# A change to a kernel

A Trainium2 kernel in raw Bass. Each change is traced through the code before it is run; then its result is given, and at the end why.

## The inputs

From the reference program:

~~~python
kernel_name = 'mk_prb_d1_jaxref_r4_11364c'
_drawn_inputs = setup_inputs
def setup_inputs(seed: int=0):
    np.random.seed(seed)
    _w = jnp.asarray
    def _L0_attn_setup():
        import jax, jax.numpy as jnp
        import numpy as np
        DIM = 256
        HEADS = 16
        HEAD_DIM = DIM // HEADS
        B, S = (4, 1024)
        key = jax.random.key(seed)
        ks = jax.random.split(key, 8)
        sc = 1.0 / np.sqrt(DIM)
        return {'x': jax.random.normal(ks[0], (B, S, DIM), dtype=jnp.float32), 'Wq': jax.random.normal(ks[1], (DIM, DIM), dtype=jnp.float32) * sc, 'Wk': jax.random.normal(ks[2], (DIM, DIM), dtype=jnp.float32) * sc, 'Wv': jax.random.normal(ks[3], (DIM, DIM), dtype=jnp.float32) * sc, 'Wp': jax.random.normal(ks[4], (DIM, DIM), dtype=jnp.float32) * sc, 'bp': jnp.zeros((DIM,), dtype=jnp.float32), 'conv_w': jax.random.normal(ks[5], (DIM, 3), dtype=jnp.float32) * (1.0 / np.sqrt(3.0)), 'conv_b': jnp.zeros((DIM,), dtype=jnp.float32)}
    _L0_attn_in = _L0_attn_setup()
    def _L0_ffn_setup():
        import jax, jax.numpy as jnp
        import numpy as np
        DIM = 256
        HIDDEN = 768
        SCALE = 1.0 / 127.0
        def _dequant(w_int, dtype):
            return w_int.astype(dtype) * jnp.asarray(SCALE, dtype)
        key = jax.random.key(seed)
        k_x, k_g, k_u, k_d = jax.random.split(key, 4)
        x = jax.random.normal(k_x, (4, 512, DIM), dtype=jnp.float32)
        w_gate = jax.random.randint(k_g, (HIDDEN, DIM), -127, 128, dtype=jnp.int32)
        w_up = jax.random.randint(k_u, (HIDDEN, DIM), -127, 128, dtype=jnp.int32)
        w_down = jax.random.randint(k_d, (DIM, HIDDEN), -127, 128, dtype=jnp.int32)
        return {'x': x, 'w_gate': w_gate, 'w_up': w_up, 'w_down': w_down}
    _L0_ffn_in = _L0_ffn_setup()
    _d = {'L0_attn_x': _L0_attn_in['x'], 'L0_attn_Wq': _L0_attn_in['Wq'], 'L0_attn_Wk': _L0_attn_in['Wk'], 'L0_attn_Wv': _L0_attn_in['Wv'], 'L0_attn_Wp': _L0_attn_in['Wp'], 'L0_attn_bp': _L0_attn_in['bp'], 'L0_attn_conv_w': _L0_attn_in['conv_w'], 'L0_attn_conv_b': _L0_attn_in['conv_b'], 'L0_ffn_w_gate': _L0_ffn_in['w_gate'], 'L0_ffn_w_up': _L0_ffn_in['w_up'], 'L0_ffn_w_down': _L0_ffn_in['w_down']}
    _x0 = _d['L0_attn_x']
    _d['L0_attn_x'] = jax.random.normal(jax.random.fold_in(jax.random.key(seed), 1), (8, 1024, 256), dtype=_x0.dtype)
    del _x0
    return _d
def setup_inputs(seed=0):
    import zlib
    import numpy as np
    out = dict(_drawn_inputs(seed))
    spreads = {'L0_attn_bp': (0.0, 2.0), 'L0_attn_conv_b': (0.0, 2.0)}
    factors = {'L0_attn_Wq': 64.0,
     'L0_attn_Wk': 64.0,
     'L0_attn_Wv': 64.0,
     'L0_attn_Wp': 8.0,
     'L0_attn_conv_w': 8.0}
    for name, (base, spread) in spreads.items():
        noise = np.random.default_rng([zlib.crc32(name.encode()), seed]).standard_normal(out[name].shape)
        drawn = base * np.exp(spread * noise) if base else spread * noise
        out[name] = jnp.asarray(drawn.astype(out[name].dtype))
    for name, factor in factors.items():
        out[name] = (out[name] * factor).astype(out[name].dtype)
    return out
~~~

## The kernel

This version passes the check below. Parts that the changes do not touch are left out, as marked.

~~~python
from contextlib import ExitStack
import concourse.bass as bass
from concourse import mybir
ALU = mybir.AluOpType
ACT = mybir.ActivationFunctionType
AX = mybir.AxisListType
F32 = mybir.dt.float32
F16 = mybir.dt.float16
I32 = mybir.dt.int32
P = 128
CHUNK = 512
TILES = CHUNK // P
PAIR = 2 * P
BANK = 512
HEADS = 16
EPS = 1e-5
FFN_SCALE = 1.0 / 127.0
EXPONENT = 0x7F800000
EXACT_INT = 2048.0
X_UP = 2.0 ** 10
W_UP = 2.0 ** 14
# ... lines 22 to 28 stand in the diff
Y_SPLIT = (2, 3)
Y_PROJECT = 4
def build(nc, x, wqT, wkT, wvT, wpT, bp, conv_w, conv_b, wgT, wuT, wdT, out):
    NB, S, D = x.shape
    HID = wgT.shape[1]
    KT = D // P
    J = HID // P
    HPB = HEADS // KT
    HD = D // HEADS
    CB = S // CHUNK
    GROUP = 32
    G = P // GROUP
    AW = P + HPB
    VW = GROUP + 1
    assert CB == 2 and KT == 2 and TILES == 4 and KT * D == BANK and KT * PAIR == BANK
# ... lines 44 to 47 left out
    with ExitStack() as ctx:
# ... lines 49 to 53 left out
        w_raw = {n: sb(f"w{n}_raw", [P, KT, D]) for n in names}
        ffn_raw = {n: sb(f"w{n}_int", [P, HID * D // P], I32) for n in "gud"}
        kv_w = [sb(f"kv_w{h}", [P, KT, 2 * D], F16) for h in "hl"]
        q_w = [sb(f"q_w{h}", [P, KT, D], F16) for h in "hl"]
        p_w = [sb(f"p_w{h}", [P, KT, D], F16) for h in "hl"]
        g_w = [sb(f"g_w{h}", [P, KT, HID], F16) for h in "hl"]
        u_w = [sb(f"u_w{h}", [P, KT, HID], F16) for h in "hl"]
# ... lines 61 to 63 left out
        cw = sb("cw", [P, KT, 3])
        cb = sb("cb", [P, KT])
# ... lines 66 to 68 left out
        half = sb("half", [P, TILES])
        GROUPS = [["k", "v", "q"], ["g", "u"], ["d", "cw", "cb", "p"]]
# ... lines 71 to 87 left out
        x_in = sb("x_in", [P, CB, TILES, D])
        bn_raw = sb("bn_raw", [P, CB, TILES, 6])
        ln_tmp = sb("ln_tmp", [P, 5, TILES])
        neg_mean = sb("neg_mean", [P, CB, TILES])
        var_eps = sb("var_eps", [P, CB, TILES])
        rstd = sb("rstd", [P, CB, TILES])
        xn = sb("xn", [P, TILES, D])
        xb = sb("xb", [P, CB, TILES, D])
        xT = sb("xT", [P, CB, KT, CHUNK + 2])
        xn_h = sb("xn_h", [P, TILES, D], F16)
        xn_l = sb("xn_l", [P, TILES, D], F16)
        xh = sb("xh", [P, CB, TILES, KT, P], F16)
        xl = sb("xl", [P, CB, TILES, KT, P], F16)
# ... lines 101 to 104 left out
        k_sb = sb("k_sb", [P, TILES, D])
        v_sb = sb("v_sb", [P, TILES, KT * G, VW])
        q_neg = sb("q_neg", [P, KT, CHUNK])
        q_exp = sb("q_exp", [P, KT, CHUNK])
        q_relu = sb("q_relu", [P, KT, CHUNK])
        q_sb = sb("q_sb", [P, CB, KT, CHUNK])
# ... lines 111 to 115 left out
        attn = sb("attn", [P, TILES, D])
        local = sb("local", [P, KT, S])
        y = sb("y", [P, KT, CHUNK])
        yh = sb("yh", [P, KT, CHUNK], F16)
        yl = sb("yl", [P, KT, CHUNK], F16)
        act_g = sb("act_g", [P, 2, CHUNK])
        hid = sb("hid", [P, 2, CHUNK])
        hh = sb("hh", [P, J, CHUNK], F16)
        hl = sb("hl", [P, J, CHUNK], F16)
        res = sb("res", [P, CB, TILES, D])
        out_sb = sb("out_sb", [P, CB, TILES, D])
        ps = ctx.enter_context(nc.psum_tensor("ps", [P, 8, BANK], F32))
        def gate_bank(j):
            return 2 * ((j + 1) % 2)
        STATE = 6
# ... lines 131 to 134 left out
        FIRST_TURNED = [6, 5]
# ... lines 136 to 155 left out
        k_hi, v_hi, kv_lo, q_hi, q_lo = sem("k_hi"), sem("v_hi"), sem("kv_lo"), sem("q_hi"), sem("q_lo")
        p_hi, p_lo, d_hi, d_lo = sem("p_hi"), sem("p_lo"), sem("d_hi"), sem("d_lo")
        gate_up_hi, gate_up_lo = sem("gate_up_hi"), sem("gate_up_lo")
        gate_up_seen, down_seen = sem("gate_up_wide_seen"), sem("down_wide_seen")
        taps_made = sem("taps_made")
# ... lines 161 to 168 left out
        bias_in, sums_due, norms_due = sem("bias_loaded"), sem("sums_due"), sem("norms_due")
# ... lines 170 to 173 left out
        xh_turned, xl_turned, xT_ready = sem("xh_turned"), sem("xl_turned"), sem("xT_ready")
# ... lines 175 to 177 left out
        q_done, q_parts, q_ready = sem("q_done"), sem("q_parts"), sem("q_ready")
# ... lines 179 to 185 left out
        mid_tap, left_tap, conv_done = sem("mid_tap"), sem("left_tap"), sem("conv_done")
# ... lines 187 to 198 left out
        def _(sp):
            def load_weights(n, w, raw):
                sp.dma_start(raw, w.rearrange("(k p) n -> p k n", p=P)).then_inc(w_in[n], 16)
            def ffn_rows(n, w):
                return ffn_raw[n][:, :].rearrange("p (k n) -> p k n", n=w.shape[1])
            def turn(b, c, pairs, slot):
                for tokens, channels, ready, turned in pairs:
                    sp.wait_ge(ready, at(b, c, 2, 0))
                    sp.sem_inc(turns_due, 1)
                    sp.dma_start_transpose(slot(channels).rearrange("p i k t -> p (i k) t"),
                                           tokens[:, :, :].rearrange("p i d -> p (i d)")).then_inc(turned, 16)
            def turn_x(b, c):
                turn(b, c, [(xn_h, xh, xn_h_ready, xh_turned), (xn_l, xl, xn_l_ready, xl_turned)],
                     lambda channels: channels[:, c, :, :, :])
            sp.dma_start(x_in[:, 0, 0:2, :], x_v[0][:, 0:2, :]).then_inc(first_x[0], 16)
            load_weights("q", wqT, w_raw["q"][:, :, :])
# ... lines 215 to 218 left out
            load_weights("p", wpT, w_raw["p"][:, :, :])
# ... lines 220 to 223 left out
            def fill_bias(c):
                sp.dma_start(xb[:, c, :, :],
                             bp_sb[:, :].unsqueeze(1).broadcast_to([P, TILES, D])).then_inc(xb_filled[c], 16)
# ... lines 227 to 232 left out
            def store_pair(b, c, p):
                tiles = slice(2 * p, 2 * p + 2)
                sp.wait_ge(out_ready, at(b, c, 2, p + 1))
                sp.dma_start(out_v[b * CB + c][:, tiles, :], out_sb[:, c, tiles, :]).then_inc(out_stored[c], 16)
            def step(b, c, attend, ahead):
                if not (isinstance(b, int) and b == NB - 1):
                    sp.wait_ge(xn_ready, at(b, c, 2, 2))
                    if isinstance(b, int) and b == 0 and c == 0:
# ... lines 241 to 244 left out
                if attend:
                    store(b - 1, c)
                if not (isinstance(b, int) and b == NB - 1):
# ... lines 248 to 257 left out
        def _(pool):
            def add_x(b, c):
                pool.wait_ge(xb_filled[c], b * 16 + 16)
                pool.sem_inc(sums_due, 1)
                pool.dma_start(xb[:, c, :, :], x_v[CB * b + c], accum_op=ALU.add).then_inc(xb_summed[c], 16)
            def normalise(c, i):
                return nc.gpsimd.tensor_scalar(xn[:, i, :], x_in[:, c, i, :], neg_mean[:, c, i:i + 1],
                                               rstd[:, c, i:i + 1], ALU.add, ALU.mult)
            def layernorm(b, c):
                pool.wait_ge(ln_ready, at(b, c, 1, 1))
                nc.gpsimd.tensor_tensor(rstd[:, c, :], var_eps[:, c, :], half[:, :], ALU.pow).then_inc(rstd_ready, 1)
# ... lines 269 to 276 stand in the diff
                for i in range(TILES):
                    ins = normalise(c, i)
                    if i % 2 == 1:
                        ins.then_inc(xn_ready, 1)
            def put_xT(b, c):
                pool.wait_ge(xh_turned, at(b, c, 16, 0))
                pool.wait_ge(xl_turned, at(b, c, 16, 0))
                if isinstance(b, int) and b == 0:
                    pool.wait_ge(first_xl, 1)
                else:
                    pool.wait_ge(conv_done, at(b, c, KT, -KT))
                if c == 1:
                    nc.gpsimd.tensor_tensor(xT[:, 0, :, CHUNK + 1:CHUNK + 2], xh[:, 1, 0, :, 0:1],
# ... lines 290 to 299 stand in the diff
            nc.gpsimd.memset(head_mask[:, :], 1.0).then_inc(consts, 1)
            nc.gpsimd.memset(v_sb[:, :, :, GROUP:VW], 1.0).then_inc(ones_made, 1)
            nc.gpsimd.memset(xT[:, 0, :, 0:1], 0.0).then_inc(ones_made, 1)
            nc.gpsimd.memset(xT[:, 1, :, CHUNK + 1:CHUNK + 2], 0.0).then_inc(ones_made, 1)
            pool.wait_ge(consts, 4)
            nc.gpsimd.affine_select(out=ident[:, :], in_=ident[:, :], compare_op=ALU.not_equal, fill=1.0,
                                    base=0, pattern=[[-1, P]], channel_multiplier=1).then_inc(consts, 1)
# ... lines 307 to 314 left out
            pool.wait_ge(rstd_ready, 1)
            normalise(0, 2).then_inc(xn_ready, 1)
            normalise(0, 3).then_inc(xn_ready, 1)
            pool.wait_ge(first_xh, 1)
            nc.gpsimd.tensor_tensor(xl[:, 0, :, :, :], xT[:, 0, :, 1:1 + CHUNK].rearrange("p k (i t) -> p i k t", i=TILES),
                                    xh[:, 0, :, :, :], ALU.subtract).then_inc(first_xl, 1)
            def first_keys(p):
# ... lines 322 to 327 stand in the diff
            first_keys(0)
            def step(b, c, attend, ahead):
                if ahead:
# ... lines 331 to 336 stand in the diff
                            nc.gpsimd.tensor_tensor(xn_l[:, tiles, :], xn[:, tiles, :], xn_h[:, tiles, :],
                                                    ALU.subtract).then_inc(xn_l_ready, 1)
                        pool.wait_ge(scaled[2], 1)
                        pool.sem_inc(norms_due, 1)
                        nc.gpsimd.tensor_scalar(d_w[0][:, D_BY_ACT:J, :],
                                                ffn_raw["d"][:, D_BY_ACT * D:J * D].rearrange("p (k n) -> p k n", n=D),
# ... lines 343 to 358 stand in the diff
                    pool.wait_ge(tap_scaled, side * KT + k + 1)
                    pool.wait_ge(before, at(NB - 1, 1, KT, k + 1))
                    here = local[:, k, CHUNK:S]
                    nc.gpsimd.tensor_tensor(here, here, tap_part[side][:, k, :], ALU.add).then_inc(done, 1)
            for p in range(2):
                cols = slice(p * PAIR, (p + 1) * PAIR)
                pool.wait_ge(yh_ready, at(NB - 1, 0, 2, p + 1))
                nc.gpsimd.tensor_tensor(yl[:, :, cols], y[:, :, cols], yh[:, :, cols],
                                        ALU.subtract).then_inc(yl_ready, 1)
        @block.scalar
        def _(act):
            def x_high(b, c, pairs=(0, 1)):
                for p in pairs:
                    act.wait_ge(xn_ready, at(b, c, 2, p + 1))
                    if p == 0 and not (isinstance(b, int) and b == 0):
                        act.wait_ge(xh_turned, at(b, c, 16, -16))
                    tiles = slice(2 * p, 2 * p + 2)
                    nc.scalar.activation(xn_h[:, tiles, :], xn[:, tiles, :], ACT.Copy).then_inc(xn_h_ready, 1)
            act.dma_start(x_in[:, 0, 2:TILES, :], x_v[0][:, 2:TILES, :]).then_inc(first_x[1], 16)
            for n, w in (("k", wkT), ("v", wvT)):
                act.dma_start(w_raw[n][:, :, :], w.rearrange("(k p) n -> p k n", p=P)).then_inc(w_in[n], 16)
            nc.scalar.preload_act_table(ACT.Exp)
            def high(dst, src, name, done):
                g = [name in names for names in GROUPS].index(True)
                act.wait_ge(scaled[g], 1)
                nc.scalar.activation(dst, src, ACT.Copy, scale=col(scale_up, name)).then_inc(done, 1)
            for p in range(2):
                act.wait_ge(first_turned, p + 1)
                nc.scalar.activation(xT[:, 0, :, 1 + p * PAIR:1 + (p + 1) * PAIR], halves(FIRST_TURNED[p]),
                                     ACT.Copy).then_inc(first_xT, 1)
            act.wait_ge(first_xT, 2)
            nc.scalar.activation(xh[:, 0, :, :, :], xT[:, 0, :, 1:1 + CHUNK].rearrange("p k (i t) -> p i k t", i=TILES),
# ... lines 391 to 400 stand in the diff
                if side == 0 and k == 0:
                    act.wait_ge(k_ready, NB * CB * 2)
                nc.scalar.activation(tap_part[side][:, k, :], xT[:, 1, k, 2 * side:2 * side + CHUNK], ACT.Copy,
                                     scale=cw[:, k, 2 * side:2 * side + 1]).then_inc(tap_scaled, 1)
            def y_high(b, c, p):
                cols = slice(p * PAIR, (p + 1) * PAIR)
                act.wait_ge(y_ready, at(b, c, 2, p + 1))
                nc.scalar.activation(yh[:, :, cols], y[:, :, cols], ACT.Copy).then_inc(yh_ready, 1)
            def step(b, c, attend, ahead):
                past = not (isinstance(b, int) and b == 0 and c == 0)
                def key_parts(p):
                    bank = 2 * p
                    act.wait_ge(kv_done, at(b, c, 2, p + 1))
                    if past:
                        act.wait_ge(k_ready, at(b, c - 1, 2, p + 1))
                    nc.scalar.activation(k_neg[:, p, :, :], ps[:, bank:bank + 2, 0:D], ACT.Relu,
                                         scale=k_flip if past else -1.0 / X_UP).then_inc(k_flipped, 1)
                    nc.scalar.activation(k_relu[:, p, :, :], ps[:, bank:bank + 2, 0:D], ACT.Relu,
                                         scale=k_down if past else 1.0 / X_UP)
                    if not past and p == 0:
                        high(q_w[0][:, :, :], w_raw["q"][:, :, :], "q", q_hi)
                    if past:
                        act.wait_ge(acc_done, at(b, c - 1, 2, p + 1))
                    elif p == 0:
                        act.wait_ge(ones_made, 3)
                    for i in range(2):
                        ins = nc.scalar.activation(v_sb[:, 2 * p + i, :, 0:GROUP],
# ... lines 428 to 433 stand in the diff
                def query_parts():
                    act.wait_ge(q_done, at(b, c, 1, 1))
                    if past:
                        act.wait_ge(q_ready, at(b, c - 1, 1, 1))
                    bank = 0 if past else FIRST_Q
                    nc.scalar.activation(q_neg[:, :, :], ps[:, bank:bank + 2, :], ACT.Relu,
                                         scale=q_flip).then_inc(q_flipped, 1)
                    act.wait_ge(q_flipped, at(b, c, 1, 1))
                    nc.scalar.activation(q_exp[:, :, :], q_neg[:, :, :], ACT.Exp, scale=-1.0).then_inc(q_parts, 1)
                def silu(j):
                    act.wait_ge(gu_done, at(b, c, J, j + 1))
                    if past or j >= 2:
                        act.wait_ge(hid_ready, at(b, c, J, j - 1))
                    nc.scalar.activation(act_g[:, j % 2, :], ps[:, gate_bank(j), :], ACT.Silu,
                                         scale=silu_in).then_inc(silu_ready, 1)
                def hidden_high(j):
                    act.wait_ge(hid_ready, at(b, c, J, j + 1))
                    if past and j == 0:
                        act.wait_ge(down_done, at(b, c - 1, 2, 2))
# ... lines 453 to 481 stand in the diff
                        y_high(b - 1, c, 1)
                    if past and ahead and j == (X_SPLIT if attend else FIRST_X_SPLIT):
                        x_high(*((b, 1) if c == 0 else (b + 1, 0)))
                    if not ahead and j == 4:
                        for k in range(KT):
                            middle_tap(b, c, k)
# ... lines 488 to 490 left out
                hidden_high(J - 1)
                if ahead:
                    nc.scalar.preload_act_table(ACT.Exp)
                    if not past:
                        query_parts()
                        nc.scalar.activation(q_relu[:, :, :], ps[:, FIRST_Q:FIRST_Q + 2, :], ACT.Relu,
# ... lines 497 to 505 left out
        def _(dve):
            def stats(b, c):
                first = isinstance(b, int) and b == 0 and c == 0
                if not first:
                    dve.wait_ge(x_loaded[c], (b + c) * 16)
                for i in range(TILES):
# ... lines 512 to 516 left out
                dve.wait_ge(bn_seen, at(b, c, TILES, TILES))
                nc.vector.tensor_tensor(apart, even[:, :, 1], odd[:, :, 1], ALU.subtract)
                nc.vector.tensor_tensor(spread, even[:, :, 2], odd[:, :, 2], ALU.add)
                nc.vector.tensor_tensor(total, even[:, :, 1], odd[:, :, 1], ALU.add).then_inc(bn_merged, 1)
                dve.wait_ge(bn_merged, at(b, c, 1, 1))
                nc.vector.tensor_scalar(neg_mean[:, c, :], total, -0.5, None, ALU.mult)
                nc.vector.scalar_tensor_tensor(out=square, in0=apart, scalar=0.25, in1=apart, op0=ALU.mult,
                                               op1=ALU.mult).then_inc(bn_squared, 1)
                dve.wait_ge(bn_squared, at(b, c, 1, 1))
                nc.vector.scalar_tensor_tensor(out=var, in0=spread, scalar=1.0 / D, in1=square, op0=ALU.mult,
                                               op1=ALU.add).then_inc(bn_var, 1)
                dve.wait_ge(bn_var, at(b, c, 1, 1))
                nc.vector.tensor_scalar(var_eps[:, c, :], var, EPS, X_UP ** -2,
                                        ALU.add, ALU.mult).then_inc(ln_ready, 1)
            def x_low(b, c, p):
# ... lines 532 to 534 left out
                tiles = slice(2 * p, 2 * p + 2)
# ... lines 536 to 538 left out
            def scale_op(ins):
                ops[0] += 1
                ins.then_inc(small_op, 1)
                dve.wait_ge(small_op, ops[0])
            def across(g):
# ... lines 544 to 547 left out
                nc.vector.tensor_scalar(spread[0:n, 0:n], ident[0:n, 0:n], group_max[0:n, :], None,
                                        ALU.mult).then_inc(max_spread[g], 1)
            def powers(g):
# ... lines 551 to 557 left out
                scale_op(nc.vector.tensor_scalar(up, up, W_UP, None, ALU.mult))
# ... lines 559 to 562 left out
            def weight_maximum(n):
                dve.wait_ge(w_in[n], 16)
                if n in w_raw:
                    maximum(n, w_raw[n][:, :, :], AX.XY)
                else:
                    maximum(n, ffn_raw[n][:, :], AX.X)
            def low(dst, src, name, hi, halved, n, done):
                dve.wait_ge(halved, n)
                nc.vector.scalar_tensor_tensor(out=dst, in0=src, scalar=col(scale_up, name), in1=hi, op0=ALU.mult,
                                               op1=ALU.subtract).then_inc(done, 1)
            def ffn_blocks(n, k):
                return ffn_raw[n][:, :].rearrange("p (k n) -> p k n", k=k)
            def gate_up_high(n, w, src):
                nc.vector.tensor_scalar(w, src, col(scale_up, n), None, ALU.mult).then_inc(gate_up_hi, 1)
            def feature_scales(n, flip, down):
                nc.vector.tensor_scalar(flip, col(power, n), -1.0 / (X_UP * W_UP), None, ALU.mult)
                return nc.vector.tensor_scalar(down, col(power, n), 1.0 / (X_UP * W_UP), None, ALU.mult)
# ... lines 580 to 582 left out
            for i in range(2):
                ins = nc.vector.tensor_scalar(xn[:, i, :], x_in[:, 0, i, :], neg_mean[:, 0, i:i + 1],
                                              rstd[:, 0, i:i + 1], ALU.add, ALU.mult)
            ins.then_inc(first_normed, 1)
# ... lines 587 to 596 left out
            def gate_up_scales():
                powers(1)
                nc.vector.tensor_scalar(silu_in, col(power, "g"), FFN_SCALE / (X_UP * W_UP), None, ALU.mult)
                nc.vector.tensor_scalar(h_mul, col(scale_up, "g"), H_DOWN / W_UP, None, ALU.mult).then_inc(scaled[1], 1)
                scale_op(nc.vector.tensor_scalar(wide[:, 0:2], group(over_all, 1), EXACT_INT, None, ALU.is_gt))
                nc.vector.tensor_reduce(gate_up_wide[:, :], wide[:, 0:2], AX.X, ALU.max).then_inc(gate_up_seen, 1)
            def gate_up_low_halves():
                dve.wait_ge(gate_up_seen, 1)
                with dve.If(dve.value_load(gate_up_wide[0:1, 0:1].bitcast(I32))):
                    for n, w in (("g", g_w), ("u", u_w)):
                        low(w[1][:, :, :], ffn_blocks(n, KT), n, w[0][:, :, :], gate_up_hi, 3, gate_up_lo)
# ... lines 608 to 612 left out
            def down_scales():
                powers(2)
                scale_op(nc.vector.scalar_tensor_tensor(out=part_d, in0=col(power, "g"),
                                                        scalar=FFN_SCALE ** 2 / (H_DOWN * X_UP * W_UP * W_UP),
                                                        in1=col(power, "u"), op0=ALU.mult, op1=ALU.mult))
                nc.vector.tensor_scalar(wide[:, 2:3], col(over_all, "d"), EXACT_INT, None,
                                        ALU.is_gt).then_inc(down_seen, 1)
                nc.vector.tensor_tensor(f_down, part_d, col(power, "d"), ALU.mult).then_inc(scaled[2], 1)
# ... lines 621 to 627 left out
            def attention_scales():
# ... lines 629 to 636 left out
                nc.vector.tensor_tensor(cb[:, :], cb_raw[:, :], y_up.broadcast_to([P, KT]), ALU.mult).then_inc(taps_made, 1)
                nc.vector.scalar_tensor_tensor(out=cw[:, :, :], in0=cw_raw[:, :, :], scalar=1.0 / X_UP,
                                               in1=y_up.unsqueeze(2).broadcast_to([P, KT, 3]), op0=ALU.mult,
                                               op1=ALU.mult).then_inc(taps_made, 1)
# ... lines 641 to 644 left out
            def normalise(b, c, p, banks):
# ... lines 646 to 655 left out
                nc.vector.tensor_tensor(
# ... lines 657 to 659 left out
                    ALU.mult).then_inc(attn_ready, 1)
            def put_y(b, c, p, banks):
                cols = slice(p * PAIR, (p + 1) * PAIR)
# ... lines 663 to 665 left out
                if not (isinstance(b, int) and b == 0 and c == 0):
                    dve.wait_ge(yl_ready, at(b, c, 2, p - 1))
                    dve.wait_ge(wp_done, at(b, c, 2, p - 1))
                nc.vector.scalar_tensor_tensor(out=y[:, :, cols], in0=halves(banks[p]), scalar=attn_to_y,
                                               in1=local[:, :, c * CHUNK + p * PAIR:c * CHUNK + (p + 1) * PAIR],
                                               op0=ALU.mult, op1=ALU.add).then_inc(y_ready, 1)
            def y_low(b, c, p):
                cols = slice(p * PAIR, (p + 1) * PAIR)
                dve.wait_ge(yh_ready, at(b, c, 2, p + 1))
                nc.vector.tensor_tensor(yl[:, :, cols], y[:, :, cols], yh[:, :, cols],
                                        ALU.subtract).then_inc(yl_ready, 1)
            def output(b, c, p, banks):
                dve.wait_ge(wp_done, at(b, c, 2, p + 1))
                dve.wait_ge(res_ready, at(b, c, 2, p + 1))
                if not (isinstance(b, int) and b == 0):
                    dve.wait_ge(out_stored[c], b * 16)
                nc.vector.scalar_tensor_tensor(out=out_sb[:, c, 2 * p:2 * p + 2, :], in0=halves(banks[p]),
                                               scalar=y_down, in1=res[:, c, 2 * p:2 * p + 2, :],
                                               op0=ALU.mult, op1=ALU.add).then_inc(out_ready, 1)
            def last_output(banks):
# ... lines 686 to 688 left out
                for i in range(2):
                    nc.vector.scalar_tensor_tensor(out=out_sb[:, 1, 2 + i, :], in0=ps[:, banks[1], i * D:(i + 1) * D],
                                                   scalar=y_down, in1=res[:, 1, 2 + i, :],
                                                   op0=ALU.mult, op1=ALU.add).then_inc(out_ready, 1)
            def tap(b, c, k, side):
                done, before = (left_tap, mid_tap) if side == 0 else (conv_done, left_tap)
                dve.wait_ge(before, at(b, c, KT, k + 1))
                here = local[:, k, c * CHUNK:(c + 1) * CHUNK]
                nc.vector.scalar_tensor_tensor(out=here, in0=xT[:, c, k, side:side + CHUNK],
                                               scalar=cw[:, k, side:side + 1], in1=here,
                                               op0=ALU.mult, op1=ALU.add).then_inc(done, 1)
            def step(b, c, attend, ahead):
                past = not (isinstance(b, int) and b == 0 and c == 0)
                nb, ncx = (b, 1) if c == 0 else (b + 1, 0)
                if past:
                    pb, pc = (b, 0) if c == 1 else (b - 1, 1)
                def put_k(p):
                    dve.wait_ge(k_parts, at(b, c, 2, p + 1))
                    if past:
                        dve.wait_ge(acc_done, at(b, c - 1, 2, p + 1))
                    nc.vector.tensor_tensor(k_sb[:, 2 * p:2 * p + 2, :], k_exp[:, p, :, :], k_relu[:, p, :, :],
                                            ALU.add).then_inc(k_ready, 1)
                def relu_q():
                    dve.wait_ge(q_flipped, at(b, c, 1, 1))
                    if past:
                        dve.wait_ge(q_ready, at(b, c - 1, 1, 1))
                    bank = 0 if past else FIRST_Q
                    nc.vector.tensor_scalar(q_relu[:, :, :], ps[:, bank:bank + 2, :], q_down, 0.0, ALU.mult,
                                            ALU.max).then_inc(q_read, 1)
                def put_q():
                    dve.wait_ge(q_parts, at(b, c, 1, 1))
                    dve.wait_ge(q_read, at(b, c, 1, 1))
                    nc.vector.tensor_tensor(q_sb[:, c, :, :], q_exp[:, :, :], q_relu[:, :, :],
                                            ALU.add).then_inc(q_ready, 1)
                def put_state():
# ... lines 724 to 728 left out
                    if isinstance(b, int) and b == 0:
                        dve.wait_ge(consts, 7)
                    dve.wait_ge(acc_kept, at(b, c, 1, 0))
                    nc.vector.tensor_tensor(whole_acc[:, :, :], first_acc[:, :, :], acc, ALU.add).then_inc(acc_kept, 1)
                    dve.wait_ge(acc_kept, at(b, c, 1, 1))
                    nc.vector.tensor_tensor(
# ... lines 735 to 737 left out
                        .broadcast_to([P, KT, G, GROUP]), ALU.mult)
                    nc.vector.tensor_tensor(state[:, :, P:AW],
                                            whole_acc[:, :, GROUP:VW].broadcast_to([P, KT, HPB]),
                                            head_mask[:, 0:P:HD].unsqueeze(1).broadcast_to([P, KT, HPB]),
                                            ALU.mult).then_inc(state_ready, 1)
                def hidden(j):
                    dve.wait_ge(silu_ready, at(b, c, J, j + 1))
                    if past or j >= 2:
                        dve.wait_ge(hl_ready, at(b, c, J, j - 1))
                    nc.vector.scalar_tensor_tensor(out=hid[:, j % 2, :], in0=act_g[:, j % 2, :], scalar=h_mul,
                                                   in1=ps[:, gate_bank(j) + 1, :], op0=ALU.mult,
                                                   op1=ALU.mult).then_inc(hid_ready, 1)
                def hidden_low(j):
                    dve.wait_ge(hh_ready, at(b, c, J, j + 1))
                    nc.vector.tensor_tensor(hl[:, j, :], hid[:, j % 2, :], hh[:, j, :],
                                            ALU.subtract).then_inc(hl_ready, 1)
                def put_res(p, banks):
                    dve.wait_ge(down_done, at(b, c, 2, p + 1))
                    dve.wait_ge(xb_summed[c], b * 16 + 16)
                    if attend:
                        dve.wait_ge(out_ready, at(b - 1, c, 2, p + 1))
                    nc.vector.scalar_tensor_tensor(out=res[:, c, 2 * p:2 * p + 2, :], in0=halves(banks[p]),
                                                   scalar=f_down, in1=xb[:, c, 2 * p:2 * p + 2, :],
                                                   op0=ALU.mult, op1=ALU.add).then_inc(res_ready, 1)
                if not past:
                    gate_up_scales()
# ... lines 764 to 772 stand in the diff
                    hidden(2)
# ... lines 774 to 783 stand in the diff
                    hidden_low(5)
                    down_low_half()
                    attention_scales()
                    low(kv_w[1][:, :, 0:D], w_raw["k"][:, :, :], "k", kv_w[0][:, :, 0:D], k_hi, 1, kv_lo)
                    low(kv_w[1][:, :, D:2 * D], w_raw["v"][:, :, :], "v", kv_w[0][:, :, D:2 * D], v_hi, 1, kv_lo)
                    put_res(0, DOWN)
                    put_res(1, DOWN)
# ... lines 791 to 795 left out
                if attend:
# ... lines 797 to 799 left out
                if not attend:
# ... lines 801 to 804 left out
                if attend:
# ... lines 806 to 809 left out
                if ahead:
                    for j in range(J):
                        hidden(j)
                        if j == 0:
                            put_q()
                        if j >= 1:
                            hidden_low(j - 1)
                        if attend and j == Y_SPLIT[0]:
                            y_low(b - 1, c, 0)
                        if attend and j == Y_SPLIT[1]:
                            y_low(b - 1, c, 1)
                        if j == (X_SPLIT if attend else FIRST_X_SPLIT):
                            x_low(nb, ncx, 0)
                            x_low(nb, ncx, 1)
                        if j == 4 and not attend:
                            projection_scales()
                    hidden_low(J - 1)
                    put_state()
                    if attend:
                        output(b - 1, c, 0, WP)
                        output(b - 1, c, 1, WP)
                    if not attend:
                        low(p_w[1][:, :, :], w_raw["p"][:, :, :], "p", p_w[0][:, :, :], p_hi, 1, p_lo)
                    put_res(0, DOWN)
                    put_res(1, DOWN)
                else:
                    hidden(0)
                    y_low(b - 1, c, 0)
                    hidden(1)
                    hidden_low(0)
                    y_low(b - 1, c, 1)
                    put_state()
                    hidden(2)
                    hidden_low(1)
                    output(b - 1, c, 0, WP)
                    hidden(3)
                    output(b - 1, c, 1, WP)
                    hidden_low(2)
                    put_q()
                    hidden(4)
                    hidden_low(3)
                    normalise(b, 0, 0, LAST_QKV[0])
                    hidden(5)
                    normalise(b, 0, 1, LAST_QKV[0])
                    put_y(b, 0, 0, LAST_YT[0])
                    hidden_low(4)
                    put_y(b, 0, 1, LAST_YT[0])
                    hidden_low(5)
# ... lines 858 to 871 left out
        def _(pe):
            def tiles_of(bank):
                return ps[:, bank, :].rearrange("p (i t) -> p i t", i=TILES)
            TERMS = [(0, 0), (1, 0), (0, 1)]
            def three(dst, stat, mov):
                for n, (s, m) in enumerate(TERMS):
                    for k in range(KT):
                        ins = nc.tensor.matmul(dst, stat(s, k), mov(m, k), start=(n == 0 and k == 0),
                                               stop=(n == len(TERMS) - 1 and k == KT - 1))
                return ins
# ... lines 882 to 896 left out
            def turn_first(p):
# ... lines 898 to 901 left out
                for i in range(2):
                    for k in range(KT):
                        ins = nc.tensor.transpose(ps[:, FIRST_TURNED[p], k * PAIR + i * P:k * PAIR + (i + 1) * P],
                                                  xn[:, 2 * p + i, k * P:(k + 1) * P], ident[:, :])
                ins.then_inc(first_turned, 1)
            def project_first(p, i, n):
# ... lines 908 to 910 left out
                for k in range(KT):
                    ins = nc.tensor.matmul(ps[:, t, half * D:(half + 1) * D], xT[:, 0, k, 1 + t * P:1 + (t + 1) * P],
                                           w_raw[n][:, k, :], start=(k == 0), stop=(k == KT - 1))
                if (i, n) == (1, "v"):
                    ins.then_inc(kv_done, 1)
# ... lines 916 to 918 left out
            def query(b, c, p, banks):
                if p == 0:
                    pe.wait_ge(state_ready, b + 1)
                    pe.wait_ge(q_ready, at(b, c, 1, 1))
                for i in (2 * p, 2 * p + 1):
                    for k in range(KT):
                        ins = nc.tensor.matmul(ps[:, banks[p] + i % 2, k * AW:(k + 1) * AW], q_sb[:, c, k, i * P:(i + 1) * P],
                                               state[:, k, :], start=True, stop=True)
                ins.then_inc(qkv_done, 1)
            def transpose_attn(b, c, p, banks):
                pe.wait_ge(attn_ready, at(b, c, 2, p + 1))
                for i in range(2):
                    for k in range(KT):
                        ins = nc.tensor.transpose(ps[:, banks[p], k * PAIR + i * P:k * PAIR + (i + 1) * P],
                                                  attn[:, 2 * p + i, k * P:(k + 1) * P], ident[:, :])
                ins.then_inc(yT_done, 1)
            def project_y(b, c, p, banks):
                pe.wait_ge(yl_ready, at(b, c, 2, p + 1))
                for i in range(2):
                    t = slice((2 * p + i) * P, (2 * p + i + 1) * P)
                    ins = three(ps[:, banks[p], i * D:(i + 1) * D], lambda s, k: (yh, yl)[s][:, k, t],
                                lambda m, k: p_w[m][:, k, :])
                ins.then_inc(wp_done, 1)
            def step(b, c, attend, ahead):
                zero = isinstance(b, int) and b == 0
                past = not (zero and c == 0)
                x2 = [xh, xl]
                def project_kv(p):
# ... lines 947 to 954 left out
                    for n, (s, m) in enumerate(TERMS):
                        if n == 1:
                            pe.wait_ge(xl_turned, at(b, c, 16, 0))
                        elif n == 2 and zero:
                            pe.wait_ge(kv_lo, 2)
                        for i in range(2):
                            for k in range(KT):
                                ins = nc.tensor.matmul(ps[:, 2 * p + i, :], x2[s][:, c, 2 * p + i, k, :], kv_w[m][:, k, :],
                                                       start=(n == 0 and k == 0),
                                                       stop=(n == len(TERMS) - 1 and k == KT - 1))
                    ins.then_inc(kv_done, 1)
                def accumulate(p):
                    pe.wait_ge(k_ready, at(b, c, 2, p + 1))
                    pe.wait_ge(v_ready, at(b, c, 2, p + 1))
                    if p == 0 and past:
                        pe.wait_ge(acc_kept, at(b, c, 1, 0))
                    if p == 0 and attend:
                        pe.wait_ge(attn_ready, at(b - 1, c, 2, 2))
                    for i in (2 * p, 2 * p + 1):
                        for k in range(KT):
                            for g in range(G):
                                rows = slice(g * GROUP, (g + 1) * GROUP)
                                ins = nc.tensor.matmul(ps[rows, STATE, k * VW:(k + 1) * VW],
                                                       k_sb[:, i, k * P + g * GROUP:k * P + (g + 1) * GROUP],
                                                       v_sb[:, i, k * G + g, :], start=(i == 0 and k == 0),
                                                       stop=(i == TILES - 1), skip_group_check=True,
                                                       tile_position=(0, g * GROUP))
                    ins.then_inc(acc_done, 1)
                def project_q():
                    if past:
# ... lines 985 to 989 left out
                    bank = 0 if past else FIRST_Q
                    for m in range(KT):
                        ins = three(tiles_of(bank + m), lambda s, k: q_w[s][:, k, m * P:(m + 1) * P],
                                    lambda s, k: x2[s][:, c, :, k, :])
                    ins.then_inc(q_done, 1)
                def gate_up(j):
                    if j == 0:
                        pe.wait_ge(v_ready, at(b, c, 2, 2))
                    elif j == 1 and not past:
                        pe.wait_ge(v_ready, 1)
                    elif j == 1:
                        pe.wait_ge(q_read, at(b, c, 1, 1))
                    else:
                        pe.wait_ge(hid_ready, at(b, c, J, j - 1))
                    for n, w in enumerate((g_w, u_w)):
                        dst = tiles_of(gate_bank(j) + n)
                        cols = slice(j * P, (j + 1) * P)
                        for k in range(KT):
                            nc.tensor.matmul(dst, w[0][:, k, cols], xh[:, c, :, k, :], start=(k == 0), stop=False)
                    with pe.If(is_wide["gate_up"]):
                        pe.wait_ge(gate_up_lo, 2)
                        for n, w in enumerate((g_w, u_w)):
                            for k in range(KT):
                                nc.tensor.matmul(tiles_of(gate_bank(j) + n), w[1][:, k, j * P:(j + 1) * P],
                                                 xh[:, c, :, k, :], start=False, stop=False)
                    for n, w in enumerate((g_w, u_w)):
                        for k in range(KT):
                            ins = nc.tensor.matmul(tiles_of(gate_bank(j) + n), w[0][:, k, j * P:(j + 1) * P],
                                                   xl[:, c, :, k, :], start=False, stop=(k == KT - 1))
                    ins.then_inc(gu_done, 1)
                def down(p, banks):
                    def both(h, w, j, start=False, stop=False):
                        for i in range(2):
                            t = slice((2 * p + i) * P, (2 * p + i + 1) * P)
                            ins = nc.tensor.matmul(ps[:, banks[p], i * D:(i + 1) * D], h[:, j, t], w[:, j, :],
                                                   start=start and i == 0, stop=stop, skip_group_check=True)
                        return ins
# ... lines 1027 to 1043 left out
                    for j in range(J - 2, J):
                        ins = low_half(j)
                    ins.then_inc(down_done, 1)
                if not past:
# ... lines 1048 to 1061 left out
                    is_wide["gate_up"] = pe.value_load(gate_up_wide[0:1, 0:1].bitcast(I32))
                    pe.wait_ge(gate_up_hi, 3)
                    gate_up(0)
                    gate_up(1)
                    gate_up(2)
                    accumulate(0)
                    gate_up(3)
                    turn_maxima(2)
# ... lines 1070 to 1078 stand in the diff
                    down(1, DOWN)
                    return
                project_kv(0)
                if attend:
                    pe.wait_ge(res_ready, at(b, c - 1, 2, 2))
                    pe.wait_ge(acc_kept, at(b, c, 1, 0))
                    query(b - 1, c, 0, QKV)
# ... lines 1086 to 1089 left out
                if attend:
# ... lines 1091 to 1093 left out
                gate_up(0)
                gate_up(1)
                if isinstance(b, int) and b == 1 and c == 0:
                    pe.wait_ge(p_hi, 1)
                    pe.wait_ge(p_lo, 1)
                if ahead:
                    for j in range(2, J):
                        gate_up(j)
                        if attend and j == Y_PROJECT:
                            project_y(b - 1, c, 0, WP)
                    if attend:
# ... lines 1105 to 1107 left out
                    if past and not attend:
                        pe.wait_ge(res_ready, at(b, c - 1, 2, 2))
                    down(1, DOWN)
                else:
                    first, second = 0, 1
                    gate_up(2)
                    project_y(b - 1, c, 0, WP)
                    gate_up(3)
                    project_y(b - 1, c, 1, WP)
                    gate_up(4)
# ... lines 1118 to 1120 left out
                    gate_up(5)
# ... lines 1122 to 1157 left out
~~~

## The check

Each version is built for the chip and then run in the instruction-level simulator with its race detector on. The run must end, and the outputs must be finite and agree with the reference within bounds. A version can fail by a data race, a semaphore race, a deadlock, NaN or inf, wrong values, a read of memory that it has not written, or a refusal by the build. The simulator fills memory that was never written with NaN and refuses most reads of bytes that still belong to an earlier tile.

## Change 1, to the kernel above

~~~diff
--- before.py
+++ after.py
@@ -22,7 +22,6 @@
 H_DOWN = 2.0 ** -20
 TINY = 2.0 ** -96
 WARM_UP = 18
-D_SPLIT = 3
 D_BY_ACT = 4
 X_SPLIT = 4
 FIRST_X_SPLIT = 3
@@ -269,8 +268,6 @@
                 pool.wait_ge(rstd_ready, at(b, c, 1, 1))
                 if isinstance(b, int) and b == 0:
                     pool.wait_ge(first_turned, 2)
-                    if c == 1:
-                        first_keys(1)
                 else:
                     pool.wait_ge(xn_l_ready, at(b, c, 2, -2))
                 pool.sem_inc(norms_due, 1)
@@ -290,10 +287,8 @@
                                             xl[:, 1, 0, :, 0:1], ALU.add)
                     nc.gpsimd.tensor_tensor(xT[:, 1, :, 0:1], xh[:, 0, TILES - 1, :, P - 1:P],
                                             xl[:, 0, TILES - 1, :, P - 1:P], ALU.add)
-                for i in range(TILES):
-                    ins = nc.gpsimd.tensor_tensor(xT[:, c, :, 1 + i * P:1 + (i + 1) * P], xh[:, c, i, :, :],
-                                                  xl[:, c, i, :, :], ALU.add)
-                ins.then_inc(xT_ready, 1)
+                nc.gpsimd.tensor_tensor(xT[:, c, :, 1:1 + CHUNK].rearrange("p k (i t) -> p i k t", i=TILES),
+                                        xh[:, c, :, :, :], xl[:, c, :, :, :], ALU.add).then_inc(xT_ready, 1)
             nc.gpsimd.memset(half[:, :], -0.5).then_inc(consts, 1)
             nc.gpsimd.memset(ones[:, :], 1.0).then_inc(consts, 1)
             nc.gpsimd.memset(ident[:, :], 0.0).then_inc(consts, 1)
@@ -322,6 +317,13 @@
                 pool.wait_ge(k_parts, p + 1)
                 nc.gpsimd.tensor_tensor(k_sb[:, 2 * p:2 * p + 2, :], k_exp[:, p, :, :], k_relu[:, p, :, :],
                                         ALU.add).then_inc(k_ready, 1)
+            def first_middle_taps():
+                pool.wait_ge(taps_made, 2)
+                pool.sem_inc(norms_due, 1)
+                pool.wait_ge(xT_ready, 1)
+                for k in range(KT):
+                    nc.gpsimd.tensor_scalar(local[:, k, 0:CHUNK], xT[:, 0, k, 1:1 + CHUNK], cw[:, k, 1:2],
+                                            cb[:, k:k + 1], ALU.mult, ALU.add).then_inc(mid_tap, 1)
             pool.wait_ge(gate_up_seen, 1)
             pool.sem_inc(norms_due, 1)
             pool.wait_ge(gate_up_hi, 3)
@@ -331,6 +333,7 @@
                     nb, ncx = (b, 1) if c == 0 else (b + 1, 0)
                     layernorm(nb, ncx)
                     if isinstance(b, int) and b == 0 and c == 0:
+                        first_keys(1)
                         for p in range(2):
                             pool.wait_ge(xn_h_ready, p + 1)
                             tiles = slice(2 * p, 2 * p + 2)
@@ -343,16 +346,16 @@
                                                 col(scale_up, "d"), None, ALU.mult).then_inc(d_hi, 1)
                         add_x(0, 0)
                     add_x(nb, ncx)
+                    if isinstance(b, int) and b == 0 and c == 0:
+                        pool.wait_ge(kv_lo, 2)
                     put_xT(nb, ncx)
                 if isinstance(b, int) and b == 0 and c == 0:
+                    first_middle_taps()
+                    pool.wait_ge(left_tap, KT)
                     pool.wait_ge(q_parts, 1)
                     pool.wait_ge(q_read, 1)
-                    for k in range(KT):
-                        for p in range(2):
-                            cols = slice(p * PAIR, (p + 1) * PAIR)
-                            ins = nc.gpsimd.tensor_tensor(q_sb[:, 0, k, cols], q_exp[:, k, cols], q_relu[:, k, cols],
-                                                          ALU.add)
-                    ins.then_inc(q_ready, 1)
+                    nc.gpsimd.tensor_tensor(q_sb[:, 0, :, :], q_exp[:, :, :], q_relu[:, :, :],
+                                            ALU.add).then_inc(q_ready, 1)
             run(pool, step)
             for side, done, before in ((0, left_tap, mid_tap), (1, conv_done, left_tap)):
                 for k in range(KT):
@@ -391,10 +394,10 @@
                                  ACT.Copy).then_inc(first_xh, 1)
             def middle_tap(b, c, k):
                 if k == 0:
-                    if not (isinstance(b, int) and b == 0):
+                    if isinstance(b, int) and b == 0:
+                        act.wait_ge(taps_made, 2)
+                    else:
                         act.wait_ge(y_ready, at(b - 1, c, 2, 2))
-                    elif c == 0:
-                        act.wait_ge(taps_made, 2)
                 nc.scalar.activation(local[:, k, c * CHUNK:(c + 1) * CHUNK], xT[:, c, k, 1:1 + CHUNK],
                                      ACT.Identity, scale=cw[:, k, 1:2], bias=cb[:, k:k + 1]).then_inc(mid_tap, 1)
             def outer_tap(side, k):
@@ -428,6 +431,8 @@
                                                    ps[:, bank + i, D:2 * D].rearrange("p (g n) -> p g n", n=GROUP),
                                                    ACT.Copy, scale=1.0 if past else col(scale_up, "v"))
                     ins.then_inc(v_ready, 1)
+                    if not past and p == 1:
+                        high(u_w[0][:, 0, :], ffn_raw["u"][:, 0:HID], "u", gate_up_hi)
                     act.wait_ge(k_flipped, at(b, c, 2, p + 1))
                     nc.scalar.activation(k_exp[:, p, :, :], k_neg[:, p, :, :], ACT.Exp,
                                          scale=-1.0).then_inc(k_parts, 1)
@@ -453,29 +458,36 @@
                     nc.scalar.activation(hh[:, j, :], hid[:, j % 2, :], ACT.Copy).then_inc(hh_ready, 1)
                 if past:
                     act.wait_ge(xT_ready, at(b, c, 1, 0))
-                    for k in range(KT):
-                        middle_tap(*((b, 0) if c == 1 else (b - 1, 1)), k)
+                    if not (isinstance(b, int) and b == 0):
+                        for k in range(KT):
+                            middle_tap(*((b, 0) if c == 1 else (b - 1, 1)), k)
                 key_parts(0)
                 key_parts(1)
                 if past:
                     query_parts()
-                else:
-                    high(u_w[0][:, 0, :], ffn_raw["u"][:, 0:HID], "u", gate_up_hi)
                 nc.scalar.preload_act_table(ACT.Silu)
                 for j in range(J):
                     silu(j)
-                    if j == 2 and past and not attend:
-                        high(p_w[0][:, :, :], w_raw["p"][:, :, :], "p", p_hi)
-                    if j >= 1:
-                        hidden_high(j - 1)
-                    if j == 0 and not past:
+                    if past:
+                        if j == 2 and not attend:
+                            high(p_w[0][:, :, :], w_raw["p"][:, :, :], "p", p_hi)
+                        if j >= 1:
+                            hidden_high(j - 1)
+                    elif j == 0:
                         high(kv_w[0][:, :, D:2 * D], w_raw["v"][:, :, :], "v", v_hi)
+                    elif j == 1:
+                        hidden_high(0)
+                        x_high(0, 1, (0,))
+                    elif j == 2:
+                        x_high(0, 1, (1,))
+                        hidden_high(1)
                         high(kv_w[0][:, :, 0:D], w_raw["k"][:, :, :], "k", k_hi)
-                    if j in (0, 1) and not past:
-                        x_high(0, 1, (j,))
-                    if j == D_SPLIT and not past:
+                    elif j == 4:
                         high(d_w[0][:, 0:D_BY_ACT, :],
                              ffn_raw["d"][:, 0:D_BY_ACT * D].rearrange("p (k n) -> p k n", n=D), "d", d_hi)
+                        hidden_high(3)
+                    else:
+                        hidden_high(j - 1)
                     if attend and j == (Y_SPLIT[0] if ahead else 0):
                         y_high(b - 1, c, 0)
                     if attend and j == (Y_SPLIT[1] if ahead else 1):
@@ -764,9 +776,9 @@
                     gate_up_high("g", g_w[0][:, :, :], ffn_blocks("g", KT))
                     gate_up_high("u", u_w[0][:, 1, :], ffn_raw["u"][:, HID:2 * HID])
                     stats(nb, ncx)
+                    gate_up_low_halves()
                     hidden(0)
                     weight_maximum("d")
-                    gate_up_low_halves()
                     hidden(1)
                     late_maxima()
                     hidden_low(0)
@@ -774,10 +786,10 @@
                     across(2)
                     hidden_low(1)
                     hidden(3)
+                    down_scales()
+                    hidden_low(2)
+                    hidden(4)
                     put_state()
-                    hidden_low(2)
-                    down_scales()
-                    hidden(4)
                     hidden_low(3)
                     hidden(5)
                     hidden_low(4)
@@ -1070,9 +1082,9 @@
                     accumulate(1)
                     spread_maxima(2)
                     gate_up(4)
+                    gate_up(5)
                     pe.wait_ge(down_seen, 1)
                     is_wide["down"] = pe.value_load(wide[0:1, 2:3].bitcast(I32))
-                    gate_up(5)
                     pe.wait_ge(hid_ready, J - 1)
                     pe.wait_ge(d_hi, 2)
                     down(0, DOWN)
~~~

### Trace

1. Hunks in order.
   - `D_SPLIT` is dropped.
   - Pool `layernorm(0,1)` loses `first_keys(1)`, which moves behind it.
   - The body of `put_xT` becomes one op on `xT[:, c, :, 1:513]`.
   - `first_middle_taps` is new. It touches `local[:, k, 0:512]`, `mid_tap`, `norms_due`, `taps_made` and `xT_ready`.
   - Pool step (0,0) gains `kv_lo >= 2` before `put_xT` and `left_tap >= 2` before the query sum, which becomes one op.
   - ACT `middle_tap` waits on `taps_made` for all b == 0 and is skipped for chunk (0,0).
   - ACT issues `high(u)` inside `key_parts(1)`, and its first-step loop is reordered.
   - DVE moves `gate_up_low_halves`, `down_scales` and `put_state`.
   - PE issues `gate_up(5)` before the `down_seen` load.

2. Does the name `D_SPLIT` survive? Its only printed use, `if j == D_SPLIT and not past`, is removed in the same diff.

3. Does the moved `first_keys(1)` lose cover for the `xn` rewrite? `layernorm(0,1)` still has `pool.wait_ge(first_turned, 2)`, so both PE transposes have finished with `xn`. `k_sb[:, 2:4]` is read only by `accumulate(1)`, which waits `k_ready >= 2`. `first_keys(1)` waits `k_parts >= 2` and supplies it.

4. Can `high(u)` inside `key_parts(1)` form a loop? It waits `scaled[1]`, set by DVE `gate_up_scales()`, the first printed call of DVE's first step. Pool waits `gate_up_hi >= 3` before `first_keys(0)`. The three increments are DVE g, DVE u second half and ACT u first half. ACT reaches its share after `kv_done >= 2` and `v_ready`, neither of which needs Pool's `k_ready`. PE's printed `accumulate(0)` comes only after `gate_up(2)`. PE lines 1048 to 1061 are left out. No loop shows.

5. `gate_up_low_halves()` now precedes `hidden(0)`. The wide branch waits `gate_up_hi >= 3`, met as above. The FFN integers are within ±127, below `EXACT_INT` 2048, so the branch is not taken. If taken, PE's `gate_up_lo` wait in `gate_up(0)` would be served before DVE blocks on `silu_ready`.

6. First-step pipeline by hand.
   - ACT: silu0, v, silu1, hh0, x_high p0, silu2, x_high p1, hh1, k, silu3, hh2, silu4, d, hh3, silu5, hh4, hh5.
   - DVE: hid0, hid1, hl0, hid2, across(2), hl1, hid3, down_scales, hl2, hid4, put_state, hl3, hid5, hl4, hl5.
   - PE: gu0, gu1, gu2, acc0, gu3, turn_maxima(2), acc1, spread_maxima(2), gu4, gu5.

   `x_high` waits `xn_ready` 3 and 4, given by Pool's `layernorm(0,1)`. That needs `ln_ready` from `stats`, issued before `hidden(0)`, and `first_turned`. `hidden(2)` needs `hl_ready >= 1` from hl0. hl0 needs hh0, placed after silu1, and `gu1` waits `v_ready >= 1`. `hidden(3)` needs `hl_ready >= 2`; hl1 precedes it, and hh1 follows x_high p1, whose input is already made. This closes.

7. Does `high(d)` at j == 4 deadlock with `down_scales`? ACT waits `scaled[2]` after silu4. DVE reaches `down_scales` after hid3, which needs silu3 only. `powers(2)` needs `spread_maxima(2)`, behind `accumulate(1)`; Pool supplies `k_ready` 2 from step 3. Neither needs ACT past silu3. Then hl2 needs hh2 (issued at j == 3), hid4 needs silu4 and `hl_ready >= 3` (hl2 just before), and hid5 needs `hl_ready >= 4` (hl3 before).

8. PE side: `gate_up(5)` waits `hid_ready >= 4`, that is hid3. Its banks are 0 and 1, last used by j = 3, so the count matches. `wide[:, 2:3]` is written before `down_seen`, and PE still waits for it before the load. `put_state` moves later, but the next accumulate waits `acc_kept`.

9. Merged `put_xT`: the output rearranged "p k (i t) -> p i k t" is [128, 4, 2, 128], the shape of `xh[:, c]`. The `first_xl` instruction uses the same form. The edge-column writes precede it on Pool, whose queue is FIFO with each core serving its own partitions in turn. The `q_sb` op covers [128, 2, 512] of SBUF on all three operands.

10. Pool's `kv_lo >= 2`: DVE issues both `low(kv_w...)` after `attention_scales()`, needing `v_hi` and `k_hi` from ACT at j = 0 and j = 2. DVE reaches them without xT. The following `put_res` needs `down_done` and `xb_summed`; Pool's `d_hi` and `add_x` both precede the new wait.

11. New taps: `xT[:, 0, k, 1:513]` was written by ACT and is ordered by `first_xT`, then `first_xh`, which Pool awaited. `cw` and `cb` are covered by `taps_made >= 2`, whose two increments follow `cb` and `cw`. The arithmetic is x*cw + cb, as in ACT's Identity. The left tap reads the zero column at 0: Pool's memset raised `ones_made`, ACT awaited 3, and Pool then awaited ACT's `k_parts`. The right tap reads column 513, written in `put_xT(0,1)` before the awaited `xT_ready`.

12. Can `mid_tap` be raised by two engines without order? Pool gives 1 and 2. ACT's first call is now `middle_tap(0,1)` in step (1,0), after `xT_ready >= 2`. Pool raises that in step (0,1), after its taps. Counts are 2 and then 4, as DVE's `at` expects. The skip `not (b == 0)` hits only step (0,1). For (0,1), ACT waits `taps_made`, fitting since there is no previous y.

13. `left_tap >= 2` before Pool's `q_ready` is the riskiest wait. DVE's left taps for (0,0) need `mid_tap`, already given. If DVE ran `relu_q` of (0,1) first, it would wait `q_flipped >= 2`, which ACT gives only behind its own wait `q_ready >= 1`, and hang. The order lies in left-out lines 791 to 804, so it cannot be settled. Other predecessors such as `put_k` need `k_parts` 3, from ACT after `xT_ready >= 1`, which Pool has already raised. ACT's `query_parts`, which waits `q_ready`, comes after both `key_parts`. PE `project_kv` waits nothing on `q_ready` in its printed lines. Only that unseen order matters.

14. The extra `norms_due` increment has no printed waiter. Were it counted elsewhere the total would shift, but no printed line does so.

15. Weighing: every printed chain closes. The riskiest new access is Pool's write of `local[:, k, 0:512]`, closed by `taps_made >= 2` and by DVE's `dve.wait_ge(before, ...)` on `mid_tap`. The residual risk is the cycle of step 13, in unseen lines. The forecast is a pass, with deadlock as the alternative.

Verdict before the run: it passes the check (chance of passing: 77 in 100).

### Result

The version passed the check. It also gave the right result on a Trainium2 chip.

## Why change 1 passed

A near version deadlocked:

~~~text
DeadlockException: Deadlock detected!
simulate(): machine quiescent with 25 timeline(s) still parked — deadlock:
  core 0 I-1209: parked on SemWait { wait: SyncWait { sync_type: semaphore, id: 201, ant_name: Some("hl_ready"), wait_mode: sem_ge_imm, wait_value: Some(2), wait_reg: None }, receive_overhead_ns: 7 }
  core 0 I-2439: parked on SemWait { wait: SyncWait { sync_type: semaphore, id: 199, ant_name: Some("hid_ready"), wait_mode: sem_ge_imm, wait_value: Some(4), wait_reg: None }, receive_overhead_ns: 29 }
[cut]
~~~

From that version to this one:

~~~diff
--- before.py
+++ after.py
@@ -785,7 +785,7 @@
                     hidden(2)
                     across(2)
+                    hidden_low(1)
                     hidden(3)
                     down_scales()
-                    hidden_low(1)
                     hidden_low(2)
                     hidden(4)
~~~

The easiest place to break is DVE's first-step order. `hidden(3)` writes `hid[:, 1, :]`, which `hidden_low(1)` still has to read. Its guard `dve.wait_ge(hl_ready, at(b, c, J, j - 1))` has value 2 for j = 3, and only `hidden_low(0)` and `hidden_low(1)` can supply those two increments, since both are DVE's own. In this version `hidden_low(1)` stands directly before `hidden(3)`, so the count is reached.

The near version placed `hidden_low(1)` after `hidden(3)` and `down_scales()`. DVE's in-order queue then stopped on an increment issued behind the wait. The message shows exactly this: I-1209 parked on `hl_ready` >= 2.

The second line, I-2439 on `hid_ready` >= 4, is the consequence. The fourth increment is `hidden(3)`'s own. ACT's `hidden_high(3)` and `silu(5)` and PE's `gate_up(5)` wait for that value. The message does not name the engine, but ACT would already be held before both of its waits, at `high(d)` on `scaled[2]`, because `down_scales()` is also queued behind `hidden(3)`. The parked instruction is therefore most likely PE's `gate_up(5)`.

The later pairs hold by the same count: `hidden_low(2)` precedes `hidden(4)` (value 3) and `hidden_low(3)` precedes `hidden(5)` (value 4). `down_scales()` before `hidden_low(2)` closes too, because ACT's `scaled[2]` wait for `high(d)` comes after `silu(4)`, while `hidden(3)` needs only `silu(3)`. The rule comes from the code's wait values, confirmed by the message.

The trace in hindsight. The forecast was right. Step 6 decided it: "`hidden(3)` needs `hl_ready >= 2`; hl1 precedes it" is exactly the order whose reversal hung the near version. Step 7 recounts correctly for `hidden(4)` with 3 and `hidden(5)` with 4, and step 8 for `gate_up(5)` with `hid_ready` 4. Step 13 left open whether DVE's left-out lines put the left taps before `relu_q`; the completed run settles that no such hang occurs. Step 4's left-out PE lines and step 14's unseen `norms_due` waiter are likewise settled for the simulator run, and the correct chip result agrees with it.

To carry over. When a change reorders calls on one in-order engine, compute each wait's value and check that every increment which that same engine must supply is issued ahead of the wait, here `hidden_low(j - 2)` before `hidden(j)`.
